# A change to a kernel

A Trainium2 kernel in raw Bass. Each change is traced through the code before it is run; then its result is given, and at the end why.

## The inputs

The reference program's inputs, by name, type and shape:

~~~text
x: float32 [16, 256, 512]
ctx_1024: float32 [16, 256, 512]
L0_attn_ln_gamma: float32 [512]
L0_attn_ln_beta: float32 [512]
L0_attn_Wq: float32 [512, 512]
L0_attn_bq: float32 [512]
L0_attn_Wk: float32 [512, 512]
L0_attn_bk: float32 [512]
L0_attn_Wv: float32 [512, 512]
L0_attn_bv: float32 [512]
L0_attn_Wo: float32 [512, 512]
L0_attn_bo: float32 [512]
L0_xattn_Wq: float32 [512, 1024]
L0_xattn_Wk: float32 [512, 1024]
L0_xattn_Wv: float32 [512, 1024]
L0_xattn_Wo: float32 [1024, 512]
L0_ffn_Wr: float32 [512, 8]
L0_ffn_W1: float32 [8, 512, 2048]
L0_ffn_b1: float32 [8, 2048]
L0_ffn_W2: float32 [8, 2048, 512]
L0_ffn_b2: float32 [8, 512]
~~~

## The kernel

This version passes the check below. Parts that the changes do not touch are left out, as marked.

~~~python
from contextlib import ExitStack
import concourse.bass as bass
from concourse import mybir
P = 128
F32 = mybir.dt.float32
F32R = mybir.dt.float32r
BF16 = mybir.dt.bfloat16
I32 = mybir.dt.int32
ALU = mybir.AluOpType
ACT = mybir.ActivationFunctionType
AX = mybir.AxisListType
EPS = 1e-5
MASKED = -1e30
B, L, D = 16, 256, 512
T = L // P
# ... lines 16 to 19 left out
SLOTS = 2 * B
# ... lines 21 to 27 left out
class OwnSteps:
    def __init__(self, base=0):
        self.base, self.n = base, 0
    def next(self):
        self.n += 1
        return self.base + self.n
def stand(eng, sem, value, stood):
    eng.wait_ge(sem, value)
    eng.sem_inc(stood, 1)
D1 = D // HEADS
UNITS1 = []
# ... lines 39 to 45 stand in the diff
          ("S", 9), ("T", 8), ("nturn", 0, 0), ("V", 7), ("pstat",), ("nturn", 0, 1),
          ("S", 10), ("T", 9), ("nturn", 1, 0), ("V", 8), ("nturn", 1, 1), ("S", 11), ("pnorm",), ("T", 10), ("nturn", 2, 0), ("V", 9),
          ("nturn", 2, 1), ("T", 11), ("nturn", 3, 0), ("V", 10), ("nturn", 3, 1), ("V", 11), ("base",), ("nsplit", 0), ("nval", 1)]
FIRST1 = ([("nstat", 1), ("nnorm", 1), ("nz",), ("nproj", 0), ("nproj", 1), ("nstack", 0), ("nproj", 2), ("nstack", 1), ("nproj", 3),
           ("nval", 0), ("nstat", 2), ("nstack", 2), ("nnorm", 2), ("nstack", 3)]
# ... lines 51 to 56 stand in the diff
        self.made = {"dve": by_dve, "act": by_act}
        self.past = [("dve", by_dve - 1), ("dve", by_dve)]
    def next(self, by):
        bank, before = self.n % 2, self.past[self.n]
        self.n += 1
        self.made[by] = self.made[by] + 1
        self.past.append((by, self.made[by]))
        return bank, self.ready + self.n, before
def self_attention(nc, x, gamma, beta, weights, biases, rope, x1):
    with ExitStack() as ctx:
        def sb(name, shape, dt=F32):
            return ctx.enter_context(nc.sbuf_tensor(name, shape, dt))
        def sem(name):
            return ctx.enter_context(nc.semaphore(name))
        def banks(name, n):
            return [ctx.enter_context(nc.psum_tensor(f"{name}{i}", [P, 512], F32)) for i in range(n)]
# ... lines 73 to 83 left out
        with ExitStack() as sctx:
# ... lines 85 to 89 left out
            w_in = [sctx.enter_context(nc.semaphore(f"a_w_in{i}")) for i in range(4)]
            small_in = sctx.enter_context(nc.semaphore("a_small_in"))
            made = sctx.enter_context(nc.semaphore("a_made"))
            w_scaled = sctx.enter_context(nc.semaphore("a_w_scaled"))
            w_hi = sctx.enter_context(nc.semaphore("a_w_hi"))
# ... lines 95 to 98 left out
            def _(sp):
# ... lines 100 to 102 left out
                for i in range(4):
                    sp.dma_start(raw[i][:, :, :], weights[i].rearrange("(t p) n -> p t n", p=P)).then_inc(w_in[i], 16)
# ... lines 105 to 109 left out
            def _(pool):
                pool.memset(ident[:, :], 0.0).then_inc(made, 1)
# ... lines 112 to 121 left out
            def _(dve):
                dve.wait_ge(small_in, 16 * 7)
                dve.tensor_copy(brep[:, :, :], bcol[:, :].unsqueeze(2).to_broadcast([P, KT, P])).then_inc(rep_ready, 1)
                for i in range(4):
                    full = raw[i] if i == 3 else scaled[i]
                    dve.wait_ge(w_in[i], 16)
# ... lines 128 to 131 left out
                    dve.wait_ge(w_hi, i + 1)
# ... lines 133 to 139 left out
            def _(act):
                for i in range(4):
                    act.wait_ge(w_in[i], 16)
                    if i < 3:
                        act.wait_ge(w_scaled, i + 1)
                    act.activation(wh[i][:, :, :], (raw[i] if i == 3 else scaled[i])[:, :, :], ACT.Copy).then_inc(w_hi, 1)
            @block.tensor
            def _(pe):
                pe.wait_ge(rep_ready, 1)
                for i in range(3):
                    pe.wait_ge(w_in[i], 16)
# ... lines 151 to 176 left out
        names = ["xs_in", "acc_in", "out_done", "stat", "rstd_ready", "z_ready", "f_ready", "f_dve", "f_act", "z_hi",
                 "turned_ready", "turned_hi", "turned_lo", "v_hi", "v_lo",
                 "s_ready", "max_ready", "exp_done", "t_ready", "p_hi", "p_lo", "pv_done", "o_ready",
# ... lines 180 to 198 stand in the diff
                if transposed is not None:
                    sp.wait_ge(s["f_ready"], transposed)
                sp.dma_start(xs[:, :, :], x[b].rearrange("(t p) d -> p t d", p=P)).then_inc(s["xs_in"], 16)
            def store(b):
                sp.wait_ge(s["out_ready"], b + 2)
                sp.dma_start(x1[b + 1].rearrange("(t p) d -> p t d", p=P), acc[:, :, :]).then_inc(s["out_done"], 16)
# ... lines 205 to 217 stand in the diff
            store(B - 1)
            sp.wait_ge(s["out_done"], 16 * (B + 1))
        @block.gpsimd
        def _(pool):
            pool.sem_inc(s["turned_ready"], 2)
            pool.sem_inc(s["base_ready"], 1)
            def rsqrt(own, which, ready):
                pool.tensor_scalar(ve[:, which, :], mv[:, which, :, 1], EPS, None, ALU.add).then_inc(s["own_pool"], 1)
                pool.wait_ge(s["own_pool"], own.next())
                pool.tensor_tensor(rstd[:, which, :], ve[:, which, :], half[:, :], ALU.pow).then_inc(ready, 1)
            def turn(own, by_dve, n, i):
                t, w = i // 2, i % 2
                b4 = biased[i % 2][:, :].rearrange("p (h m e) -> p h m e", h=HEADS, e=2)
                sn = turn_sin[:, :].rearrange("p (h m e) -> p h m e", h=HEADS, e=2)
                cos = tables[:, w, 0, t, :].unsqueeze(1).to_broadcast([P, HEADS, D1])
                sin = tables[:, w, 1, t, :].rearrange("p (m e) -> p m e", e=2)
                pool.wait_ge(s["f_dve"], by_dve)
                pool.wait_ge(s["turned_ready"], n + 1)
                pool.tensor_tensor(turn_cos[:, :].rearrange("p (h d) -> p h d", h=HEADS),
                                   biased[i % 2][:, :].rearrange("p (h d) -> p h d", h=HEADS), cos, ALU.mult)
                for e in range(2):
                    last = pool.tensor_tensor(sn[:, :, :, e], b4[:, :, :, 1 - e],
                                              sin[:, :, e].unsqueeze(1).to_broadcast([P, HEADS, D1 // 2]), ALU.mult)
                last.then_inc(s["own_pool"], 1)
# ... lines 242 to 255 stand in the diff
                    elif step[0] == "base":
                        pool.wait_ge(s["acc_in"], 16 * (b + 1))
# ... lines 258 to 268 stand in the diff
            def body(b, order, ring):
                u0 = NU1 * b
                for step in order:
                    n, by = spare_uses(step)
                    uses = [ring.next(by) for _ in range(n)]
                    if step[0] == "S":
# ... lines 275 to 288 left out
                    elif step[0] == "nz":
                        for j, (bank, ready, _) in enumerate(uses):
                            act.wait_ge(s["f_ready"], ready)
# ... lines 292 to 299 left out
                    elif step[0] == "nturn":
                        g, w = step[1:]
                        for t, (bank, ready, _) in enumerate(uses if w == 0 else []):
                            act.wait_ge(s["f_ready"], ready)
                            act.activation(stackT[w][:, 4 * g:4 * g + 4, t * P:(t + 1) * P], F_ps[bank][:, :]
                                           .rearrange("p (h q) -> p h q", h=4), ACT.Copy).then_inc(s["f_act"], 1)
                    elif step == ("nval", 0):
                        filled = ring.made["dve"]
# ... lines 308 to 314 stand in the diff
                        bank, ready, _ = uses[0]
                        act.wait_ge(s["f_ready"], ready)
                        act.activation(oTh[t][:, :, :], F_ps[bank][:, :], ACT.Copy).then_inc(s["ot_hi"], 1)
            body(-1, FIRST1, spare_first())
            with act.Fori(0, B - 1) as b:
                body(b, ORDER1, spare(b))
            body(B - 1, LAST1, spare(B - 1))
            body(B, FINISH1, spare_last())
        @block.vector
        def _(dve):
            dve.sem_inc(s["turned_lo"], 2)
            dve.sem_inc(s["v_lo"], 2)
            dve.sem_inc(s["p_lo"], 2)
            dve.sem_inc(s["o_ready"], 2)
# ... lines 329 to 339 left out
            def body(b, order, ring, own):
                u0 = NU1 * b
                for step in order:
                    n, by = spare_uses(step)
# ... lines 344 to 378 left out
                    elif step[0] == "nproj":
                        i = step[1]
                        bank, ready, _ = uses[0]
                        dve.wait_ge(s["f_ready"], ready)
                        dve.wait_ge(s["turned_ready"], 4 * (b + 1) + i + 1)
                        dve.tensor_tensor(biased[i % 2][:, :], F_ps[bank][:, :], bias[i % 2][:, :], ALU.add).then_inc(s["f_dve"], 1)
                    elif step[0] == "nstack":
                        turned_lo(b, step[1])
                    elif step[0] == "nval":
                        t = step[1]
                        bank, ready, _ = uses[0]
                        dve.wait_ge(s["f_ready"], ready)
                        dve.wait_ge(s["v_lo"], 2 * (b + 1) + t + 1)
                        dve.tensor_tensor(vfull[t][:, :], F_ps[bank][:, :], bias[2][:, :], ALU.add).then_inc(s["f_dve"], 1)
                    elif step[0] in ("split", "nsplit"):
                        t = step[1]
                        dve.wait_ge(s["v_hi"], 2 * (b + (step[0] == "nsplit")) + t + 1)
                        dve.tensor_tensor(v[t][:, :, 1, :], vfull[t][:, :].rearrange("p (h d) -> p h d", h=HEADS), fp(v[t][:, :, 0, :]),
                                          ALU.subtract).then_inc(s["v_lo"], 1)
                    elif step[0] == "pot":
# ... lines 399 to 401 left out
                        dve.tensor_tensor(oTl[t][:, :, :], F_ps[bank][:, :].rearrange("p (a q) -> p a q", a=KT), fp(oTh[t][:, :, :]), ALU.subtract).then_inc(s["f_dve"], 1)
                    elif step[0] == "py":
                        t = step[1]
                        bank, ready, _ = uses[0]
                        dve.wait_ge(s["base_ready"], b + 1)
                        dve.wait_ge(s["f_ready"], ready)
                        dve.scalar_tensor_tensor(acc[:, t, :], acc[:, t, :], 2.0, F_ps[bank][:, :], ALU.mult, ALU.add).then_inc(s["f_dve"], 1)
                    elif step[0] == "pstat":
                        dve.wait_ge(s["f_dve"], ring.made["dve"])
# ... lines 411 to 416 left out
                    elif step[0] == "nturn":
                        g, w = step[1:]
                        for t, (bank, ready, _) in enumerate(uses if w == 1 else []):
                            dve.wait_ge(s["f_ready"], ready)
                            dve.tensor_copy(stackT[w][:, 4 * g:4 * g + 4, t * P:(t + 1) * P], F_ps[bank][:, :]
                                            .rearrange("p (h q) -> p h q", h=4)).then_inc(s["f_dve"], 1)
# ... lines 423 to 429 left out
            per_body = 1 + 4 + 1
# ... lines 431 to 435 left out
        def _(pe):
            pe.sem_inc(s["t_ready"], 2)
            pe.sem_inc(s["pv_done"], 2)
            def body(b, order, ring, first):
                u0 = NU1 * b
                split = {}
                for step in order:
                    n, by = spare_uses(step)
                    uses = [ring.next(by) for _ in range(n)]
                    if step[0] == "S":
                        u = step[1]
                        t, heads, g = UNITS1[u]
# ... lines 448 to 455 stand in the diff
                        pe.matmul(S_ps[u % 2][:, :].rearrange("p (h j) -> p h j", j=nj)[:, :, nj - P:nj], identb[:, :],
# ... lines 457 to 464 left out
                    elif step[0] == "V":
# ... lines 466 to 489 left out
                    elif step[0] == "nproj" or step[0] == "nval":
# ... lines 491 to 494 left out
                        if step == ("nproj", 0):
                            pe.wait_ge(s["f_dve"], ring.made["dve"] - 1)
# ... lines 497 to 518 left out
                    elif step[0] == "py":
# ... lines 520 to 522 left out
                        pe.wait_ge(s["f_dve"], split[t])
# ... lines 524 to 534 left out
PAIRS = HEADS // 2
WINDOW = 128
ORDER2 = []
for _m in range(PAIRS - 1):
    ORDER2 += [("S", 2 * _m), ("T", 2 * _m - 1)] + [("norm", 0)] * (_m == 0) + [("prj", _m + 1)]
    ORDER2 += [("xt", _m - 1)] if _m in (1, 2) else []
    ORDER2 += [("V", 2 * _m - 2), ("ot", _m - 2), ("S", 2 * _m + 1), ("T", 2 * _m), ("V", 2 * _m - 1), ("y", _m - 2)]
ORDER2 = [st for st in ORDER2 if st[1] >= 0]
ORDER2 += [("S", 14), ("T", 13), ("nx", 0), ("V", 12), ("ot", 5), ("S", 15), ("T", 14), ("nx", 1), ("V", 13), ("y", 5),
           ("nx", 2), ("T", 15), ("nx", 3), ("V", 14), ("ot", 6), ("V", 15), ("y", 6), ("nprj", 0), ("nv", 0), ("ot", 7), ("nv", 1),
# ... lines 545 to 550 stand in the diff
            return ctx.enter_context(nc.sbuf_tensor(name, shape, dt))
        def sem(name):
            return ctx.enter_context(nc.semaphore(name))
        def banks(name, n):
            return [ctx.enter_context(nc.psum_tensor(f"{name}{i}", [P, 512], F32)) for i in range(n)]
# ... lines 556 to 572 left out
        with ExitStack() as sctx:
            stage = [sctx.enter_context(nc.sbuf_tensor(f"c_raw{i}", [P, KT * EMBED], F32)) for i in range(3)]
            raw = [stage[i % 3][:, :].rearrange("p (t n) -> p t n", t=rows[i]) for i in range(4)]
            w_in = [sctx.enter_context(nc.semaphore(f"c_w_in{i}")) for i in range(4)]
            made = sctx.enter_context(nc.semaphore("c_made"))
            w_hi = sctx.enter_context(nc.semaphore("c_w_hi"))
            w_lo = sctx.enter_context(nc.semaphore("c_w_lo"))
            block = sctx.enter_context(nc.Block())
            @block.sync
            def _(sp):
                for i in range(4):
                    if i == 3:
                        sp.wait_ge(w_lo, 1)
                    sp.dma_start(raw[i], weights[i].rearrange("(t p) n -> p t n", p=P)).then_inc(w_in[i], 16)
            @block.gpsimd
            def _(pool):
                for m in (ident, identb, far[0], far[1]):
                    last = pool.memset(m[:, :], 0.0)
                last.then_inc(made, 1)
# ... lines 592 to 597 left out
                pool.wait_ge(made, 1)
# ... lines 599 to 603 left out
            def _(dve):
                for i in range(4):
                    dve.wait_ge(w_in[i], 16)
                    dve.wait_ge(w_hi, i + 1)
                    dve.tensor_tensor(wl[i][:, :, :], raw[i], fp(wh[i][:, :, :]), ALU.subtract).then_inc(w_lo, 1)
            @block.scalar
            def _(act):
                for i in range(4):
                    act.wait_ge(w_in[i], 16)
                    act.activation(wh[i][:, :, :], raw[i], ACT.Copy).then_inc(w_hi, 1)
# ... lines 614 to 629 left out
        names = ["xs_in", "acc_in", "out_done", "outT_done", "pooled_done", "s_ready", "s_dve", "exp_done", "max_ready", "n_hi",
                 "t_ready", "t_hi", "t_dve", "f_ready", "f_hi", "f_dve", "pv_done", "o_ready", "y_ready", "y_dve",
                 "stat", "rstd_ready", "out_ready", "outT_ready", "own_dve", "own_pool", "stood"]
        s = {n: sem("c_" + n) for n in names}
        block = ctx.enter_context(nc.Block())
        def score_banks(b):
# ... lines 636 to 643 stand in the diff
            return PAIRS * (b + (kind == "nprj")) + m + 1
        def rows_of(tensor, b):
            return tensor[b].rearrange("(t p) d -> p t d", p=P)
        @block.sync
        def _(sp):
            sp.sem_inc(s["outT_done"], 16)
            def load_inputs(b, transposed):
                if transposed is not None:
                    sp.wait_ge(s["s_ready"], transposed)
                sp.dma_start(xs[:, 0, :, :], rows_of(x1, b + 1)).then_inc(s["xs_in"], 16)
# ... lines 654 to 660 stand in the diff
                sp.dma_start(acc[:, :, :], rows_of(x1, b + 1)).then_inc(s["acc_in"], 16)
            def store(b):
                sp.wait_ge(s["out_ready"], b + 2)
                sp.dma_start(rows_of(x2, b + 1), acc[:, :, :]).then_inc(s["out_done"], 16)
# ... lines 665 to 670 stand in the diff
                batch(b, True)
            batch(B - 1, False)
# ... lines 673 to 680 left out
        def _(pool):
            pool.sem_inc(s["rstd_ready"], 1)
# ... lines 683 to 688 left out
        def _(act):
            act.sem_inc(s["exp_done"], 2)
            def body(b, order, ring, turns, first):
                for kind, i in order:
                    n, by = score_uses(kind)
                    uses = [ring.next(by) for _ in range(n)]
                    uses += [turns.next("dve") for _ in range(turn_uses(kind))]
                    if kind == "S":
                        act.wait_ge(s["max_ready"], 16 * b + i + 1)
                        for j in range(2):
                            last = act.activation(probs[i % 2][:, j, :], S_ps[uses[0][0]][:, j * L:(j + 1) * L], ACT.Exp,
                                                  bias=negmax[:, i % 2, j:j + 1], accum_out=sums[:, i % 2, i - i % 2 + j:i - i % 2 + j + 1])
                        last.then_inc(s["exp_done"], 1)
                    elif kind in ("T", "ot"):
                        bank, ready, _ = uses[0]
                        act.wait_ge(s["t_ready"], ready)
                        to, n = (pTh[i % 2][:, :, :], 512) if kind == "T" else (oTh[i % 2][:, :], L)
                        act.activation(to, T_ps[bank][:, 0:n], ACT.Copy).then_inc(s["t_hi"], 1)
                    elif kind in ("prj", "nprj"):
                        act.wait_ge(s["f_ready"], project_count(b, kind, i))
                        for j in range(2):
                            h = slice(j * D2, (j + 1) * D2)
                            act.activation(qh[i % 2][h, j, :], F_ps[h, 0:L], ACT.Copy, scale=D2 ** -0.5)
                        act.activation(kh[i % 2][:, :], F_ps[:, L:2 * L], ACT.Copy).then_inc(s["f_hi"], 1)
                    elif kind == "nx":
                        bank, ready, _ = uses[0]
                        act.wait_ge(s["s_ready"], ready)
                        act.activation(inTh[:, i // 2, 2 * (i % 2):2 * (i % 2) + 2, :], S_ps[bank][:, :], ACT.Copy).then_inc(s["n_hi"], 1)
                    elif kind == "nv":
                        bank, ready, _ = uses[0]
                        act.wait_ge(s["s_ready"], ready)
                        if not first:
                            act.wait_ge(s["pv_done"], PAIRS * (b + 1))
                        act.activation(v[i // 2][:, 8 * (i % 2):8 * (i % 2) + 8, 0, :], S_ps[bank][:, :]
                                       .rearrange("p (h d) -> p h d", h=8), ACT.Copy).then_inc(s["n_hi"], 1)
                    elif kind in ("xt", "lxt"):
                        bank, ready, _ = uses[0]
                        act.wait_ge(s["outT_done"], 16 * (b + (kind == "lxt") + 1))
                        act.wait_ge(s["s_ready"], ready)
                        act.activation(outT[:, 2 * i:2 * i + 2, :], S_ps[bank][:, :], ACT.Copy).then_inc(s["outT_ready"], 1)
# ... lines 729 to 733 left out
        def _(dve):
            dve.sem_inc(s["t_dve"], 2)
            dve.sem_inc(s["f_dve"], 1)
# ... lines 737 to 747 left out
            def body(b, order, ring, turns, own):
                for kind, i in order:
                    n, by = score_uses(kind)
                    uses = [ring.next(by) for _ in range(n)]
                    uses += [turns.next("dve") for _ in range(turn_uses(kind))]
                    if kind == "S":
                        bank, ready, _ = uses[0]
# ... lines 755 to 758 left out
                    elif kind in ("T", "ot"):
                        bank, ready, _ = uses[0]
# ... lines 761 to 775 left out
                        dve.tensor_tensor(kl[i % 2][:, :], F_ps[:, L:2 * L], fp(kh[i % 2][:, :]), ALU.subtract).then_inc(s["f_dve"], 1)
# ... lines 777 to 814 left out
            per_body = PAIRS + 1
# ... lines 816 to 819 left out
        def _(pe):
            def wait_score_bank(before, first):
                by, count = before
                if not (first and count <= 0):
                    pe.wait_ge(s["exp_done" if by == "act" else "s_dve"], count)
            def body(b, order, ring, turns, first):
                turned = {}
                for kind, i in order:
                    n, by = score_uses(kind)
                    uses = [ring.next(by) for _ in range(n)]
                    if turn_uses(kind):
                        bank, ready, before = turns.next("dve")
# ... lines 832 to 865 left out
                    elif kind in ("prj", "nprj"):
                        if kind == "nprj":
                            pe.wait_ge(s["s_dve"], ring.made["dve"])
                        pe.wait_ge(s["f_dve"], project_count(b, kind, i))
# ... lines 870 to 898 left out
                    elif kind == "nv":
# ... lines 900 to 902 left out
                        if i == 0:
                            pe.wait_ge(s["s_dve"], ring.made["dve"] - 1)
# ... lines 905 to 908 left out
                    elif kind in ("xt", "lxt"):
                        bank, _, before = uses[0]
                        pe.wait_ge(s["out_ready"], b + (kind == "lxt") + 1)
# ... lines 912 to 917 left out
            body(-1, FIRST2, SpareBanks(0, 0, 0), turn_banks(0), True)
            with pe.Fori(0, B - 1) as b:
                body(b, ORDER2, score_banks(b), turn_banks(b), False)
            body(B - 1, LAST2, score_banks(B - 1), turn_banks(B - 1), False)
FC = 4
# ... lines 923 to 934 stand in the diff
        pooled = sb("pooled", [P, KT, B + 1])
        wrs = sb("wr", [P, KT, E])
        logits, top = sb("logits", [B, E]), sb("top", [B, 8])
        index = sb("index", [B, 8], mybir.dt.uint32)
        gap, second, total = sb("gap", [B, 1]), sb("second", [B, 1]), sb("total", [B, 1])
        iota_k, iota_s, iota_b = sb("iota_k", [B, 2], I32), sb("iota_s", [B, SLOTS], I32), sb("iota_b", [B, 1], I32)
        pair_no, slot_no = sb("pair_no", [B, 2]), sb("slot_no", [B, SLOTS])
# ... lines 942 to 949 left out
        ps, pk, pt = banks[0:3]
# ... lines 951 to 954 left out
        def _(sp):
            sp.dma_start(pooled[:, :, :], pooled_in).then_inc(s["loaded"], 16)
            sp.dma_start(wrs[:, :, :], wr.rearrange("(t p) e -> p t e", p=P)).then_inc(s["loaded"], 16)
        @block.gpsimd
        def _(pool):
            pool.memset(ident[:, :], 0.0).then_inc(s["made"], 1)
# ... lines 961 to 964 left out
            pool.wait_ge(s["made"], 1)
            pool.affine_select(ident[:, :], ident[:, :], [[-1, B]], ALU.not_equal, 1.0, base=0, channel_multiplier=1).then_inc(s["made"], 1)
# ... lines 967 to 971 left out
        def _(pe):
# ... lines 973 to 977 left out
            pe.matmul(pk[0:B, 0:SLOTS], ones[:, :], spread[:, :, :], start=True, stop=True).then_inc(s["keys_ready"], 1)
# ... lines 979 to 984 left out
        def _(dve):
            done = [0]
            def own(instruction):
                done[0] += 1
                instruction.then_inc(s["own"], 1)
                dve.wait_ge(s["own"], done[0])
            dve.wait_ge(s["made"], 2)
# ... lines 992 to 1006 left out
            own(dve.tensor_scalar(total[:, :], second[:, :], 1.0, None, ALU.add))
            own(dve.reciprocal(value[:, 0, 2:3], total[:, :]))
            dve.tensor_tensor(value[:, 1, 2:3], second[:, :], value[:, 0, 2:3], ALU.mult)
            dve.wait_ge(s["keys_ready"], 1)
            for k in range(2):
                last = dve.tensor_scalar(less[:, k, :], pk[0:B, 0:SLOTS], key[:, k:k + 1], None, ALU.is_lt)
            own(last)
            own(dve.tensor_reduce(rank[:, :], less[:, :, :], AX.X, ALU.add))
            for k in range(2):
                dve.tensor_scalar(chosen[:, k, :], slot_no[:, :], rank[:, k:k + 1], None, ALU.is_equal)
# ... lines 1017 to 1023 stand in the diff
    with ExitStack() as ctx:
        def sb(name, shape, dt=F32):
            return ctx.enter_context(nc.sbuf_tensor("e_" + name, shape, dt))
        def sem(name):
            return ctx.enter_context(nc.semaphore("e_" + name))
# ... lines 1029 to 1042 stand in the diff
            @block.sync
            def _(sp):
                sp.dma_start(b1rows[:, :], b1.rearrange("e (t p) -> (e t) p", p=P)).then_inc(b1_in, 16)
            @block.gpsimd
            def _(pool):
                pool.memset(half[:, :], -0.5)
                pool.memset(ident[:, :], 0.0).then_inc(made, 1)
                pool.wait_ge(made, 1)
                pool.affine_select(ident[:, :], ident[:, :], [[-1, P]], ALU.not_equal, 1.0, base=0, channel_multiplier=1).then_inc(made, 1)
            @block.tensor
            def _(pe):
                pe.wait_ge(b1_in, 16)
                pe.wait_ge(made, 2)
                pe.transpose(H_ps[0][:, 0:P], b1rows[:, :], ident[:, :]).then_inc(turned, 1)
# ... lines 1057 to 1061 left out
        wh = {"w1": [sb(f"w1h{c}", [P, KT, 512], F32R) for c in range(FC)], "w2": [sb(f"w2h{c}", [P, FT, D], F32R) for c in range(FC)]}
        wl = {"w1": [sb(f"w1l{c}", [P, KT, 512], F32R) for c in range(FC)], "w2": [sb(f"w2l{c}", [P, FT, D], F32R) for c in range(FC)]}
# ... lines 1064 to 1074 left out
        names = ["x_in", "x_hi", "x_lo", "b2_in", "w_hi", "w_lo", "h_ready", "gelu_done", "h_hi", "h_lo", "y_done",
# ... lines 1076 to 1078 left out
        w_in = [sem(f"w_in{i}") for i in range(RING)]
        block = ctx.enter_context(nc.Block())
        def used(n, chunk):
            kind, c = chunk
# ... lines 1083 to 1109 stand in the diff
            def fetch_b1(n):
                e = pool.value_load(etab[0:1, bass.ds(n, 1)], min_val=0, max_val=E - 1)
                pool.wait_ge(s["gelu_done"], 8 * n + 4)
                pool.sem_inc(s["stood"], 1)
                pool.tensor_copy(b1cur[:, :], b1T[:, bass.ds(e, 1), :].rearrange("p o t -> p (o t)")).then_inc(s["b1_ready"], 1)
            def slot(n, more):
                b = pool.value_load(btab[0:1, bass.ds(n, 1)], min_val=0, max_val=B - 1)
                if not (isinstance(n, int) and n == 0):
                    stand(pool, s["acc_done"], 16 * n, s["stood"])
                pool.dma_start(acc[:, :, :], x2[b + 1].rearrange("(t p) d -> p t d", p=P)).then_inc(s["acc_in"], 16)
                pool.tensor_copy(wcur[:, :], table[:, 2, bass.ds(n, 1)]).then_inc(s["weight_ready"], 1)
                if more:
                    fetch_b1(n + 1)
                stand(pool, s["stat"], n + 1, s["stood"])
                pool.dma_start(x2[b + 1].rearrange("(t p) d -> p t d", p=P), acc[:, :, :]).then_inc(s["acc_done"], 16)
                pool.tensor_scalar(ve[:, :], mv[:, :, 1], EPS, None, ALU.add).then_inc(s["own_pool"], 1)
                pool.wait_ge(s["own_pool"], 2 * n + 1)
                pool.tensor_tensor(rstd[:, :], ve[:, :], half[:, :], ALU.pow).then_inc(s["own_pool"], 1)
                stand(pool, s["own_pool"], 2 * n + 2, s["stood"])
                if not (isinstance(n, int) and n == 0):
                    stand(pool, s["res_done"], 16 * n, s["stood"])
                for t in range(T):
                    last = pool.tensor_scalar(res[:, t, :], acc[:, t, :], mv[:, t, 0:1], rstd[:, t:t + 1], ALU.subtract, ALU.mult)
                last.then_inc(s["res_ready"], 1)
                stand(pool, s["res_ready"], n + 1, s["stood"])
                pool.dma_start(out[b].rearrange("(t p) d -> p t d", p=P), res[:, :, :]).then_inc(s["res_done"], 16)
# ... lines 1136 to 1140 left out
            pool.wait_ge(s["acc_done"], 16 * SLOTS)
            pool.wait_ge(s["res_done"], 16 * SLOTS)
        @block.scalar
        def _(act):
            act.sem_inc(s["gelu_done"], 4)
            def split(n, chunk):
                kind, c = chunk
                k = CHUNKS.index(chunk)
                act.wait_ge(w_in[k % RING], 16 * (8 // RING * n + k // RING + 1))
                act.activation(wh[kind][c][:, :, :], raw[k % RING][:, :, :], ACT.Copy).then_inc(s["w_hi"], 1)
            def hidden(n, c):
                if c == 0:
                    act.wait_ge(s["b1_ready"], n + 1)
                for j in range(2):
# ... lines 1155 to 1157 left out
                    for a in range(2):
                        last = act.activation(hf[j][:, a, :], H_ps[2 * (c % 2) + j][:, a * L:(a + 1) * L], ACT.Gelu,
                                              bias=b1cur[:, FT * c + 2 * j + a:FT * c + 2 * j + a + 1])
                    last.then_inc(s["gelu_done"], 1)
                for j in range(2):
# ... lines 1163 to 1178 stand in the diff
                            act.wait_ge(used_by, used(n + 1, i))
                        split(n + 1, i)
                    elif kind == "nx":
                        if not (isinstance(n, int) and n == -1):
# ... lines 1183 to 1193 stand in the diff
            dve.sem_inc(s["x_lo"], 1)
            dve.sem_inc(s["h_lo"], 2)
            dve.sem_inc(s["base_ready"], 1)
            dve.sem_inc(s["y_read"], 1)
            def split(n, chunk):
                kind, c = chunk
                k = CHUNKS.index(chunk)
                dve.wait_ge(s["w_hi"], chunk_no(n, chunk) + 1)
                dve.tensor_tensor(wl[kind][c][:, :, :], raw[k % RING][:, :, :], fp(wh[kind][c][:, :, :]), ALU.subtract).then_inc(s["w_lo"], 1)
            def hidden(n, c):
                for j in range(2):
                    g = 2 * (FC * n + c) + j
# ... lines 1206 to 1219 stand in the diff
                        dve.wait_ge(s["x_hi"], n + 2)
                        dve.tensor_tensor(xl[:, :, :], xraw[:, :, :], fp(xh[:, :, :]), ALU.subtract).then_inc(s["x_lo"], 1)
                    elif kind == "base":
                        dve.wait_ge(s["acc_in"], 16 * (n + 1))
                        dve.wait_ge(s["b2_in"], 16 * (n + 1))
                        dve.wait_ge(s["weight_ready"], n + 1)
                        for t in range(T):
                            last = dve.scalar_tensor_tensor(acc[:, t, :], b2cur[:, :], wcur[:, 0:1], acc[:, t, :], ALU.mult, ALU.add)
                        last.then_inc(s["base_ready"], 1)
                    elif kind == "end":
                        dve.wait_ge(s["base_ready"], n + 2)
                        dve.wait_ge(s["y_done"], FC * (n + 1))
                        for t in range(T):
                            last = dve.scalar_tensor_tensor(acc[:, t, :], Y_ps[t][:, :], wcur[:, 0:1], acc[:, t, :], ALU.mult, ALU.add)
                        last.then_inc(s["y_read"], 1)
                        dve.wait_ge(s["y_read"], n + 2)
                        for t in range(T):
                            last = dve.bn_stats(bn[:, t, :], acc[:, t, :])
                        last.then_inc(s["own_dve"], 1)
                        stand(dve, s["own_dve"], n + 1, s["stood"])
# ... lines 1240 to 1249 stand in the diff
                pe.wait_ge(s["w_lo"], chunk_no(n, ("w1", c)) + RING + 1)
                if c == 0:
# ... lines 1252 to 1261 left out
            def result(n, c):
                pe.wait_ge(s["w_lo"], chunk_no(n, ("w2", c)) + RING + 1)
# ... lines 1264 to 1271 left out
                last.then_inc(s["y_done"], 1)
            def body(n, order):
                for kind, i in order:
                    if kind == "h":
                        hidden(n, i)
                    elif kind == "nh":
                        hidden(n + 1, 0)
                    elif kind == "y":
                        result(n, i)
# ... lines 1281 to 1322 left out
~~~

## The check

Each version is built for the chip and then run in the instruction-level simulator with its race detector on. The run must end, and the outputs must be finite and agree with the reference within bounds. A version can fail by a data race, a semaphore race, a deadlock, NaN or inf, wrong values, a read of memory that it has not written, or a refusal by the build. The simulator fills memory that was never written with NaN and refuses most reads of bytes that still belong to an earlier tile.

## Change 1, to the kernel above

~~~diff
--- before.py
+++ after.py
@@ -39,7 +39,7 @@
 for _g in range(4):
     UNITS1 += [(0, list(range(4 * _g, 4 * _g + 4)), _g), (1, [4 * _g, 4 * _g + 1], _g), (1, [4 * _g + 2, 4 * _g + 3], _g)]
 NU1 = len(UNITS1)
-ORDER1 = [("pot", 0), ("S", 0), ("pot", 1), ("S", 1), ("py", 0), ("T", 0), ("S", 2), ("T", 1), ("nz",), ("V", 0), ("split", 1),
+ORDER1 = [("pot", 0), ("S", 0), ("pot", 1), ("split", 1), ("S", 1), ("py", 0), ("T", 0), ("nz",), ("S", 2), ("T", 1), ("V", 0),
           ("S", 3), ("T", 2), ("V", 1), ("nstat", 2), ("nproj", 0), ("S", 4), ("T", 3), ("V", 2), ("nnorm", 2), ("nproj", 1),
           ("S", 5), ("T", 4), ("V", 3), ("nstack", 0), ("nproj", 2), ("S", 6), ("T", 5), ("V", 4), ("nstack", 1), ("nproj", 3),
           ("S", 7), ("T", 6), ("V", 5), ("nstack", 2), ("nval", 0), ("S", 8), ("T", 7), ("V", 6), ("nstack", 3), ("py", 1),
@@ -51,6 +51,13 @@
           + [("nturn", _g, _w) for _g in range(4) for _w in range(2)] + [("nsplit", 0), ("nval", 1)])
 LAST1 = [st for st in ORDER1 if not st[0].startswith("n")]
 FINISH1 = [("pot", 0), ("pot", 1), ("py", 0), ("py", 1), ("pstat",), ("pnorm",)]
+def spare_uses(step):
+    return {"nz": (T, "dve"), "nproj": (1, "dve"), "nturn": (2, "dve" if step[-1] else "act"), "nval": (1, "dve"),
+            "pot": (1, "dve"), "py": (1, "dve")}.get(step[0], (0, "dve"))
+def uses_in(steps, *released_by):
+    return sum(n for n, by in map(spare_uses, steps) if by in released_by)
+def after(order, step):
+    return uses_in(order[order.index(step) + 1:], "dve")
 class SpareBanks:
     def __init__(self, ready, by_dve, by_act):
         self.ready, self.n = ready, 0
@@ -180,19 +187,17 @@
                  "ot_hi", "base_ready", "stat2", "rstd2_ready", "out_ready", "own_dve", "own_pool", "stood"]
         s = {n: sem("a_" + n) for n in names}
         block = ctx.enter_context(nc.Block())
-        def spare(b):
-            return SpareBanks(24 + 28 * b, 16 + 20 * b, 8 + 8 * b)
+        def spare(b, order=()):
+            return SpareBanks(*(uses_in(FIRST1, *by) + uses_in(ORDER1, *by) * b + uses_in(order, *by)
+                                for by in (("dve", "act"), ("dve",), ("act",))))
         def spare_first():
             return SpareBanks(0, 0, 0)
         def spare_last():
-            return SpareBanks(24 + 28 * (B - 1) + 4, 16 + 20 * (B - 1) + 4, 0)
+            return spare(B - 1, LAST1)
         def wait_spare(eng, before, first):
             by, count = before
             if not (first and isinstance(count, int) and count <= 0):
                 eng.wait_ge(s["f_" + by], count)
-        def spare_uses(step):
-            return {"nz": (T, "dve"), "nproj": (1, "dve"), "nturn": (2, "dve" if step[-1] else "act"), "nval": (1, "dve"),
-                    "pot": (1, "dve"), "py": (1, "dve")}.get(step[0], (0, "dve"))
         @block.sync
         def _(sp):
             def load_xs(b, transposed):
@@ -205,13 +210,14 @@
             def load_acc(b):
                 sp.wait_ge(s["out_done"], 16 * (b + 1))
                 sp.dma_start(acc[:, :, :], x[b].rearrange("(t p) d -> p t d", p=P)).then_inc(s["acc_in"], 16)
+            to_nz = ORDER1[:ORDER1.index(("nz",)) + 1]
             load_xs(0, None)
             load_xs(1, T)
             with sp.Fori(0, B - 2) as b:
-                load_xs(b + 2, 24 + 28 * b + 5)
+                load_xs(b + 2, spare(b, to_nz).ready)
                 store(b - 1)
                 load_acc(b)
-            load_xs(B - 1, 24 + 28 * (B - 2) + 5)
+            load_xs(B - 1, spare(B - 2, to_nz).ready)
             for b in (B - 2, B - 1):
                 store(b - 1)
                 load_acc(b)
@@ -242,14 +248,17 @@
                 pool.wait_ge(s["turned_lo"], n)
                 pool.wait_ge(s["own_pool"], own.next())
                 pool.tensor_tensor(turned[i % 2][:, :], turn_cos[:, :], turn_sin[:, :], ALU.add).then_inc(s["turned_ready"], 1)
-            def body(b, order, by_dve, own):
+            def body(b, order, ring, own):
                 for step in order:
+                    n, by = spare_uses(step)
+                    for _ in range(n):
+                        ring.next(by)
                     if step[0] == "nstat":
                         stand(pool, s["stat"], b + step[1] + 1, s["stood"])
                         rsqrt(own, 0, s["rstd_ready"])
                     elif step[0] == "nproj":
                         i = step[1]
-                        turn(own, by_dve + i, 4 * (b + 1) + i + 1, i)
+                        turn(own, ring.made["dve"], 4 * (b + 1) + i + 1, i)
                     elif step[0] == "pstat":
                         stand(pool, s["stat2"], b + 1, s["stood"])
                         rsqrt(own, 1, s["rstd2_ready"])
@@ -258,11 +267,11 @@
                         pool.tensor_tensor(acc[:, :, :], acc[:, :, :], bias[3][:, :].unsqueeze(1).to_broadcast([P, T, D]),
                                            ALU.add).then_inc(s["base_ready"], 1)
             per_body = 1 + 4 + 1
-            body(-1, FIRST1, T + 1, OwnSteps())
+            body(-1, FIRST1, spare_first(), OwnSteps())
             with pool.Fori(0, B - 1) as b:
-                body(b, ORDER1, 16 + 20 * b + 6, OwnSteps(6 + per_body * b))
-            body(B - 1, LAST1, None, OwnSteps(6 + per_body * (B - 1)))
-            body(B, FINISH1, None, OwnSteps(6 + per_body * (B - 1) + 1))
+                body(b, ORDER1, spare(b), OwnSteps(6 + per_body * b))
+            body(B - 1, LAST1, spare(B - 1), OwnSteps(6 + per_body * (B - 1)))
+            body(B, FINISH1, spare_last(), OwnSteps(6 + per_body * (B - 1) + 1))
         @block.scalar
         def _(act):
             act.sem_inc(s["exp_done"], 2)
@@ -308,7 +317,7 @@
                     elif step[0] in ("split", "nsplit"):
                         t = step[1]
                         act.wait_ge(s["pv_done"], NU1 * (b + (step[0] == "nsplit")) + 2)
-                        act.wait_ge(s["f_dve"], filled if t == 0 else 16 + 20 * b)
+                        act.wait_ge(s["f_dve"], filled if t == 0 else spare(b).made["dve"] - after(ORDER1, ("nval", 1)))
                         act.activation(v[t][:, :, 0, :], vfull[t][:, :].rearrange("p (h d) -> p h d", h=HEADS), ACT.Copy).then_inc(s["v_hi"], 1)
                     elif step[0] == "pot":
                         t = step[1]
@@ -448,8 +457,8 @@
                         nj = P * (t + 1)
                         pe.wait_ge(s["exp_done"], u0 + u + 1)
                         if u == 0:
-                            pe.wait_ge(s["f_act"], 8 + 8 * b)
-                            pe.wait_ge(s["f_dve"], 16 + 20 * b - 1)
+                            pe.wait_ge(s["f_act"], spare(b).made["act"])
+                            pe.wait_ge(s["f_dve"], spare(b).made["dve"] - after(ORDER1, ("nturn", 3, 1)))
                         for j, h in enumerate(heads):
                             pe.matmul(S_ps[u % 2][:, j * nj:(j + 1) * nj], stackT[0][:, h, t * P:(t + 1) * P],
                                       stackT[1][:, h, 0:nj], start=j == 0, stop=False)
@@ -545,6 +554,8 @@
            ("y", 7), ("nv", 2), ("nv", 3)]
 FIRST2 = [("nx", j) for j in range(4)] + [("nprj", 0), ("nv", 0), ("nv", 1), ("nv", 2), ("nv", 3)]
 LAST2 = [st for st in ORDER2 if st[0] not in ("nx", "nprj", "nv")] + [("lnorm", 0), ("lxt", 0), ("lxt", 1)]
+def score_uses(kind):
+    return {"S": (1, "act"), "xt": (1, "dve"), "lxt": (1, "dve"), "nx": (1, "dve"), "nv": (1, "dve")}.get(kind, (0, "dve"))
 def cross_attention(nc, x1, context, weights, x2, x2T, pooled_out):
     with ExitStack() as ctx:
         def sb(name, shape, dt=F32):
@@ -636,8 +647,6 @@
             return SpareBanks(8 + 26 * b, 8 + 10 * b, 2 + 16 * b)
         def turn_banks(b):
             return SpareBanks(24 * b, 24 * b + 2, 0)
-        def score_uses(kind):
-            return {"S": (1, "act"), "xt": (1, "dve"), "lxt": (1, "dve"), "nx": (1, "dve"), "nv": (1, "dve")}.get(kind, (0, "dve"))
         def turn_uses(kind):
             return 1 if kind in ("T", "ot") else 0
         def project_count(b, kind, m):
@@ -654,7 +663,7 @@
                 sp.dma_start(xs[:, 1, :, :], rows_of(context, b)).then_inc(s["xs_in"], 16)
             def batch(b, more):
                 if more:
-                    load_inputs(b + 1, 4 if isinstance(b, int) else 8 + 26 * b - 4)
+                    load_inputs(b + 1, 4 if isinstance(b, int) else 8 + 26 * (b - 1) + to_nx)
                 store(b - 1)
                 store_transposed(b)
                 sp.wait_ge(s["out_done"], 16 * (b + 1))
@@ -665,6 +674,7 @@
             def store_transposed(b):
                 sp.wait_ge(s["outT_ready"], 2 * b + 2)
                 sp.dma_start(x2T[b], outT[:, :, :]).then_inc(s["outT_done"], 16)
+            to_nx = sum(score_uses(kind)[0] for kind, _ in ORDER2[:ORDER2.index(("nx", 3)) + 1])
             load_inputs(0, None)
             batch(0, True)
             with sp.Fori(1, B - 1) as b:
@@ -923,12 +933,13 @@
 FT = FF // P // FC
 RING = 4
 CHUNKS = [("w1", 0), ("w1", 1), ("w2", 0), ("w1", 2), ("w2", 1), ("w1", 3), ("w2", 2), ("w2", 3)]
-ORDER3 = [("split", ("w2", 3)), ("h", 1), ("nsplit", ("w1", 0)), ("nsplit", ("w1", 1)), ("y", 0), ("nsplit", ("w2", 0)),
+LATE = CHUNKS[-1]
+ORDER3 = [("h", 1), ("nsplit", ("w1", 0)), ("nsplit", ("w1", 1)), ("y", 0), ("nsplit", ("w2", 0)),
           ("h", 2), ("nsplit", ("w1", 2)), ("base", 0), ("y", 1), ("nsplit", ("w2", 1)), ("h", 3), ("nsplit", ("w1", 3)),
           ("nx", 0), ("y", 2), ("nsplit", ("w2", 2)), ("nh", 0), ("y", 3), ("end", 0)]
 FIRST3 = [("nx", 0)] + [("nsplit", c) for c in CHUNKS[:2]] + [("nh", 0)] + [("nsplit", c) for c in CHUNKS[2:-1]]
 LAST3 = [st for st in ORDER3 if st[0][0] != "n"]
-def route(nc, pooled_in, wr, banks, table, etab, btab):
+def route(nc, pooled_in, wr, banks, table, etab, btab, newtab):
     with ExitStack() as ctx:
         def sb(name, shape, dt=F32):
             return ctx.enter_context(nc.sbuf_tensor("r_" + name, shape, dt))
@@ -1017,7 +1028,8 @@
             dve.tensor_copy(wide[:, :, :, :].rearrange("b k c p -> b (k c) p"), value[:, :, :].rearrange("b k c -> b (k c)")
                             .unsqueeze(2).to_broadcast([B, 6, P])).then_inc(s["wide_ready"], 1)
             dve.wait_ge(s["table_ready"], 1)
-            dve.tensor_copy(table[:, :, :], pt[:, 0:3 * SLOTS].rearrange("p (c s) -> p c s", c=3))
+            own(dve.tensor_copy(table[:, :, :], pt[:, 0:3 * SLOTS].rearrange("p (c s) -> p c s", c=3)))
+            dve.tensor_tensor(newtab[:, 1:SLOTS], table[0:1, 0, 1:SLOTS], table[0:1, 0, 0:SLOTS - 1], ALU.not_equal)
             dve.tensor_copy(etab[:, :], pt[0:1, 0:SLOTS])
             dve.tensor_copy(btab[:, :], pt[0:1, SLOTS:2 * SLOTS])
 def experts(nc, x2, x2T, pooled_in, wr, w1, b1, w2, b2, out):
@@ -1029,14 +1041,14 @@
         def banks(name, n):
             return [ctx.enter_context(nc.psum_tensor(f"e_{name}{i}", [P, 512], F32)) for i in range(n)]
         table = sb("table", [P, 3, SLOTS])
-        etab, btab = sb("etab", [1, SLOTS], I32), sb("btab", [1, SLOTS], I32)
+        etab, btab, newtab = [sb(name, [1, SLOTS], I32) for name in ("etab", "btab", "newtab")]
         b1T = sb("b1T", [P, E, FF // P])
         half = sb("half", [P, T])
         b1rows = sb("b1rows", [P, P])
         ident = sb("ident", [P, P])
         H_ps, Y_ps = banks("H", 4), banks("Y", 2)
         assert E * FF // P == P
-        route(nc, pooled_in, wr, H_ps, table, etab, btab)
+        route(nc, pooled_in, wr, H_ps, table, etab, btab, newtab)
         with ExitStack() as sctx:
             b1_in, made, turned = [sctx.enter_context(nc.semaphore("e_" + n)) for n in ("b1_in", "made", "turned")]
             block = sctx.enter_context(nc.Block())
@@ -1083,27 +1095,56 @@
             return 8 * (n - 1) + 2 * c + 2 if kind == "w1" else FC * (n - 1) + c + 1
         def chunk_no(n, chunk):
             return 8 * n + CHUNKS.index(chunk)
+        def is_new(eng, n):
+            return eng.value_load(newtab[0:1, bass.ds(n, 1)], min_val=0, max_val=1)
+        def slot_of(eng, n, late, rest):
+            if isinstance(n, int) and n == 0:
+                late(n, True)
+            else:
+                with eng.If(is_new(eng, n)):
+                    late(n, True)
+                with eng.Else():
+                    late(n, False)
+            if isinstance(n, int) and n == SLOTS - 1:
+                rest(n, LAST3, False)
+            else:
+                with eng.If(is_new(eng, n + 1)):
+                    rest(n, ORDER3, True)
+                with eng.Else():
+                    rest(n, ORDER3, False)
         @block.sync
         def _(sp):
-            def load_chunk(n, e, chunk):
+            def load_chunk(n, e, chunk, new):
                 kind, c = chunk
                 k = CHUNKS.index(chunk) % RING
                 sp.wait_ge(s["w_lo"], chunk_no(n, chunk) + 1)
+                if not new:
+                    sp.sem_inc(w_in[k], 16)
+                    return
                 if kind == "w1":
                     src = w1[e].rearrange("(k p) f -> p k f", p=P)[:, :, c * 512:(c + 1) * 512]
                 else:
                     src = w2[e].rearrange("(c a p) d -> c p a d", a=FT, p=P)[c]
                 sp.dma_start(raw[k][:, :, :], src).then_inc(w_in[k], 16)
+            def load_chunks(n, e, new):
+                for chunk in CHUNKS:
+                    load_chunk(n, e, chunk, new)
             def slot(n):
                 e = sp.value_load(etab[0:1, bass.ds(n, 1)], min_val=0, max_val=E - 1)
                 b = sp.value_load(btab[0:1, bass.ds(n, 1)], min_val=0, max_val=B - 1)
                 sp.wait_ge(s["x_lo"], n + 1)
                 sp.dma_start(xraw[:, :, :], x2T[b + 1]).then_inc(s["x_in"], 16)
-                for chunk in CHUNKS:
-                    load_chunk(n, e, chunk)
+                if isinstance(n, int):
+                    load_chunks(n, e, True)
+                else:
+                    with sp.If(is_new(sp, n)):
+                        load_chunks(n, e, True)
+                    with sp.Else():
+                        load_chunks(n, e, False)
                 sp.wait_ge(s["base_ready"], n + 1)
                 sp.dma_start(b2cur[:, :], b2[e].partition_broadcast(P)).then_inc(s["b2_in"], 16)
-            with sp.Fori(0, SLOTS) as n:
+            slot(0)
+            with sp.Fori(1, SLOTS) as n:
                 slot(n)
         @block.gpsimd
         def _(pool):
@@ -1163,16 +1204,21 @@
                     g = 2 * (FC * n + c) + j
                     act.wait_ge(s["gelu_done"], g + 5)
                     act.activation(hh[c % 2][:, 2 * j:2 * j + 2, :], hf[j][:, :, :], ACT.Copy).then_inc(s["h_hi"], 1)
-            def body(n, order):
+            def late(n, new):
+                if not new:
+                    act.sem_inc(s["w_hi"], 1)
+                    return
+                if not (isinstance(n, int) and n == 0):
+                    act.wait_ge(s["y_done"], used(n, LATE))
+                split(n, LATE)
+            def body(n, order, new):
                 for kind, i in order:
                     if kind == "h":
                         hidden(n, i)
                     elif kind == "nh":
                         hidden(n + 1, 0)
-                    elif kind == "split":
-                        if not (isinstance(n, int) and n == 0):
-                            act.wait_ge(s["y_done"], used(n, i))
-                        split(n, i)
+                    elif kind == "nsplit" and not new:
+                        act.sem_inc(s["w_hi"], 1)
                     elif kind == "nsplit":
                         if not (isinstance(n, int) and n == -1):
                             used_by = s["y_done"] if i[0] == "w2" else s["h_ready"]
@@ -1183,11 +1229,11 @@
                             act.wait_ge(s["h_ready"], 8 * n + 8)
                         act.wait_ge(s["x_in"], 16 * (n + 2))
                         act.activation(xh[:, :, :], xraw[:, :, :], ACT.Copy).then_inc(s["x_hi"], 1)
-            body(-1, FIRST3)
-            body(0, ORDER3)
+            body(-1, FIRST3, True)
+            slot_of(act, 0, late, body)
             with act.Fori(1, SLOTS - 1) as n:
-                body(n, ORDER3)
-            body(SLOTS - 1, LAST3)
+                slot_of(act, n, late, body)
+            slot_of(act, SLOTS - 1, late, body)
         @block.vector
         def _(dve):
             dve.sem_inc(s["w_lo"], RING)
@@ -1206,14 +1252,19 @@
                     dve.wait_ge(s["h_hi"], g + 1)
                     dve.tensor_tensor(hl[c % 2][:, 2 * j:2 * j + 2, :], hf[j][:, :, :], fp(hh[c % 2][:, 2 * j:2 * j + 2, :]),
                                       ALU.subtract).then_inc(s["h_lo"], 1)
-            def body(n, order):
+            def late(n, new):
+                if new:
+                    split(n, LATE)
+                else:
+                    dve.sem_inc(s["w_lo"], 1)
+            def body(n, order, new):
                 for kind, i in order:
                     if kind == "h":
                         hidden(n, i)
                     elif kind == "nh":
                         hidden(n + 1, 0)
-                    elif kind == "split":
-                        split(n, i)
+                    elif kind == "nsplit" and not new:
+                        dve.sem_inc(s["w_lo"], 1)
                     elif kind == "nsplit":
                         split(n + 1, i)
                     elif kind == "nx":
@@ -1240,10 +1291,11 @@
                         for t in range(T):
                             last = dve.bn_aggr(mv[:, t, :], bn[:, t, :])
                         last.then_inc(s["stat"], 1)
-            body(-1, FIRST3)
-            with dve.Fori(0, SLOTS - 1) as n:
-                body(n, ORDER3)
-            body(SLOTS - 1, LAST3)
+            body(-1, FIRST3, True)
+            slot_of(dve, 0, late, body)
+            with dve.Fori(1, SLOTS - 1) as n:
+                slot_of(dve, n, late, body)
+            slot_of(dve, SLOTS - 1, late, body)
         @block.tensor
         def _(pe):
             def hidden(n, c):
~~~

### Trace

1. Hunks in order.
- ORDER1: ("split", 1) moves before S1, ("nz",) before S2.
- `spare_uses` moves to module level, where `uses_in` and `after` are added; `spare(b, order)` computes its counts.
- SP: `to_nz` replaces 5.
- Pool: `ring.made["dve"]` replaces `by_dve + i`.
- ACT split and PE u == 0: computed f_dve and f_act counts.
- Cross attention: `score_uses` moves out; `to_nx` replaces -4.
- ORDER3: the split of w2 chunk 3 leaves for `late`.
- route: `newtab` [1, 32] I32, written on DVE.
- `slot_of`, `is_new`: branches on SP, ACT and DVE.
- SP, ACT, DVE: when the expert repeats, w_in, w_hi and w_lo rise by `sem_inc` alone.

2. Counts. FIRST1 for dve: nz 2, nproj 4, nturn with w=1 8, nval 2, total 16; act 8. ORDER1 for dve: pot 2, py 2, nz 2, nproj 4, nturn 8, nval 2, total 20; act 8. So `spare(b)` is (24+28b, 16+20b, 8+8b), the old constants. LAST1 gives 4 for dve and 0 for act. The act base in `spare_last` becomes nonzero, but `past` names only dve there. These agree.

3. `to_nz`: pot, pot, py 0, nz twice is 5. Pool nproj 0 in a middle body: 2+1+2+1 = 6, matching 16+20b+6; nproj 3 gives 9. In FIRST1, 2+1 = T+1. `after(ORDER1, ("nval", 1))` is 0; after ("nturn", 3, 1) only nval 1 is left, so 1. Both match the old waits.

4. Can the earlier split 1 overwrite v[1] or deadlock? ACT waits for pv_done 12b+2, met once all earlier V units finish, which PE does before this body's pot; f_dve 16+20b comes from the previous nval 1. DVE waits for v_hi 2b+2, and its subtraction follows pot 1 on both engines. Nothing here needs S1. It closes.

5. Can the earlier nz block the rings? Uses run pot0, pot1, py0, nz, nz, so nz reuses the banks released by pot1 and py0, both ahead of it on DVE. ACT and DVE have the same list order: T0, nz, S2. z comes from the previous body's nnorm. No cycle appears in the printed waits.

6. `to_nx`: S 16, xt 2, nx 4 is 22, and 8+26(b-1)+22 = 8+26b-4. Exact.

7. newtab: `own(...)` waits for the table copy before the `not_equal` reads it on DVE. Both SBUF inputs start at partition 0. Columns 1 to 31 are written; column 0 is not. `is_new` is called with n in 1..31 only: slot 0 takes `late(n, True)`, the last slot takes LAST3 unconditionally. No unwritten read.

8. Experts, count check. Each slot still raises w_lo and w_hi eight times, seven in `rest` and one in `late`; each w_in rises 32. SP's chunk i waits for w_lo i+1, so the chunk four earlier is past. Slot 0, then Fori 1..30, then slot 31 cover all. Counts agree on every branch.

9. Does dropping the repeated split remove a wait that protected hh? `hh[c % 2]` is rewritten with only gelu_done printed beside it. PE order h1, y0, h2, y1, h3, y2, nh, y3 puts result(c-2) before hidden(c), and the matmuls complete in program order, so H results for c imply that earlier read is done. The ACT lines waiting for h_ready are left out; the removed split waits are not the only evident cover.

10. Does w_hi mix engine and sequencer increments? ACT in slot 0: `late` issues the activation that raises w_hi to 8. If slot 1 repeats, h 1 follows, then `act.sem_inc(s["w_hi"], 1)`. Between them ACT waits for gelu_done g+5, the completion of a later gelu on the strict FIFO engine. The split is finished. Ordered.

11. The same question for w_lo. DVE in slot 0: w_lo starts at 4, splits 0 to 6 make 11, `late` issues `split(n, LATE)` whose completion makes 12. Slot 1 repeats: h 1 is `dve.wait_ge(s["h_hi"], g + 1)` and a subtraction, twice; then `dve.sem_inc(s["w_lo"], 1)`. The page "PSUM — Partial Sum Buffer" in the Trainium skill says a semaphore op runs on the sequencer, which waits only for dispatch of earlier engine work, so the increment is no completion signal.

12. Does any wait cover the late split before that increment? h_hi comes from ACT after its gelu; PE's hidden(0, 1) waits for w_lo of ("w1", 1), value 6, not 12. DVE itself waits on neither w_lo nor h_lo there. Any h_lo wait in ACT's left-out lines for hf[j] would concern chunk 0's subtraction, issued before the late split. Nothing printed orders the completion with the `sem_inc`.

13. Who waits on 12? PE's result(0, 3): 7 + 4 + 1 = 12. SP's chunk 11: 11 + 1 = 12. SP's can be met by the late split or by the bare increment. In the old code both increments were DVE completions, in order. For PE the wl bytes are probably covered anyway by the h_lo of chunk 3, later in the DVE FIFO; at SP's wait the semaphore ambiguity stays.

14. Does it recur? Slots are grouped by expert with 32 slots, and each new-to-repeated transition repeats the pattern. The reverse transition has the sequencer increment first, which is harmless. At late with a repeat, `end` has waited for y_read and own_dve, so nothing is outstanding.

15. w_in by `sp.sem_inc`: the earlier DMA on the same semaphore was waited for by ACT before the w_lo that SP needs, so it is complete. A raw reload after a repeated slot comes after `end`. Clean.

16. The attention edits and newtab look sound, counts agree, and no deadlock shows. What remains is w_lo: a bare increment may overtake the late split and satisfy SP's wait at 12. If the simulator treats the DVE `sem_inc` as following completion, the version passes; by the cited rule it is a semaphore race. The forecast leans to that race, with real doubt.

Verdict before the run: it fails with a semaphore race (chance of passing: 45 in 100).

### Result

The version failed with a semaphore race.

~~~text
SemaphoreRace: DVE (I-6491) increments semaphore 193:e_w_lo from 12 to 13 and is not ordered after SP (I-5610)'s wait for it >= 9, which can be met by DVE (I-6420) (incremented it to 9) and also by this update: on hardware the wait may pass after either.
~~~

## Trying a fix

Steps 11 to 13 found it: the repeated slot's first `dve.sem_inc(s["w_lo"], 1)` makes 12 into 13 unordered after split 4, which made 9. SP's `>= 9` is chunk 8's wait. DVE must first await its own twelve counts; ACT's `gelu_done` wait already orders `w_hi`.

~~~diff
--- before.py
+++ after.py
@@ -1265,4 +1265,5 @@
                         hidden(n + 1, 0)
                     elif kind == "nsplit" and not new:
+                        dve.wait_ge(s["w_lo"], chunk_no(n + 1, i) + RING)
                         dve.sem_inc(s["w_lo"], 1)
                     elif kind == "nsplit":
~~~

For chunk 0 of slot 1 the wait is 8 + 4 = 12, exactly the count before the bare increment, so every split has completed. Later chunks find 13 to 18 already made by DVE, and `late` on a repeat follows them in program order. DVE awaits only its own earlier work, so no deadlock arises. The remaining risk is a hidden fault in `w_hi`, `w_in` or a left-out wait that the removed splits had covered. Chance of passing: 84 in 100.

The patched version passed the check.

The run confirms the cure in the simulator; the patched version was not run on a chip. It also passes with ACT's bare `w_hi` increments, as the cause expected. The waits at 13 to 18 add no order, since DVE has itself just made those counts. What is given up is DVE reaching a repeated slot's first `sem_inc` before its earlier splits complete. No part of the change is undone, and no other place shows a need.

## Why change 1 failed

The Trainium skill ("PSUM — Partial Sum Buffer") gives the rule: a semaphore op on the sequencer waits only for dispatch of earlier engine work. An increment that a `>=` wait did not count is safe when ordered after the wait or after the increments it counted; here it was neither.

The old kernel raised `w_lo` beyond its seed only by split completions, which come in order on DVE. Chip harm is unclear: SP's repeat branch starts no weight DMA after its wait, and PE's protection of `wl` may rest on `h_lo` waits in left-out lines.

The trace in hindsight. The forecast before the run was right, by the real cause; steps 11 and 12 decided it. The pair was only partly named. Step 13 asked "Who waits on 12?", while the message blames SP's wait for 9, which is the seed and five completed splits: 4 + 5 = 9. Step 12 tested only the late split, though the one to 9 is equally uncovered. The result settles step 16's doubt about how the checker treats `sem_inc`.

One side step is false in its reason: step 15 says that a raw reload after a repeated slot comes after `end`. If slot 1 repeats and slot 2 is new, SP's reload for slot 2's chunk 0 waits for `w_lo` 17, which the fifth bare increment in `body(0, ...)` reaches before that body's `end`. What covers the earlier reads of `raw[0]` there is SP's wait for `base_ready` 2 at the end of slot 1, since `base` follows those splits on DVE. In the patched version DVE's wait for 12 covers them as well.

Step 10's argument that `w_hi` is ordered holds in the check: the patched version leaves those increments bare and passes. Step 13's cover by `h_lo` and step 9's waits for `h_ready` rest on left-out lines; step 14's "Slots are grouped by expert" is a guess. Its "nothing is outstanding" is too wide: the `bn_aggr` that raises `stat` comes after the wait on `own_dve` and may still run, but no split is outstanding there, so its conclusion for `w_lo` stands.

To carry over. When a branch replaces an engine instruction's completion increment by a bare `sem_inc` on the same semaphore, check that the sequencer first waits for the earlier increments, on that semaphore or through a later completion of the same engine, or does an explicit drain, or that the bare increment is ordered after each wait that counted them. Test every outstanding wait below the new value, not only the highest.
